# Moving two more batch-0 projection tiles under the tail of the layer-0 FFN, with the last FFN epilogue and rotary scratch re-homed in the attention work pool

A Trainium2 kernel in Tile, reviewed for correctness before it was run.

## The reference

~~~python
import numpy as np
import jax
import jax.numpy as jnp
def _softmax(x, axis=-1):
    return jax.nn.softmax(x, axis=axis)
def _gelu(x):
    return jax.nn.gelu(x, approximate=True)
def _silu(x):
    return jax.nn.silu(x)
def _sigmoid(x):
    return jax.nn.sigmoid(x)
def _layernorm(x, axis=-1, eps=1e-05):
    m = jnp.mean(x, axis=axis, keepdims=True)
    v = jnp.var(x, axis=axis, keepdims=True)
    return (x - m) / jnp.sqrt(v + eps)
def _scatter_add(tgt, idx, src, axis=0):
    return tgt.at[idx].add(src)
def _segment_sum(src, seg, n):
    return jax.ops.segment_sum(src, seg, n)
kernel_name = 'mk_sandwich_d2_jaxref_r4_a6207f'
def setup_inputs(seed: int=0):
    np.random.seed(seed)
    _w = jnp.asarray
    def _L0_attn_setup():
        import jax, jax.numpy as jnp
        import numpy as np
        import math
        EMBED_DIM = 512
        NUM_HEADS = 32
        GROUPS = 4
        HEAD_DIM = EMBED_DIM // NUM_HEADS
        HPG = NUM_HEADS // GROUPS
        key = jax.random.key(seed)
        k_x, k_wq, k_bq, k_wkv, k_bkv = jax.random.split(key, 5)
        B, L = (4, 1024)
        scale = 1.0 / math.sqrt(EMBED_DIM)
        return {'x': jax.random.normal(k_x, (B, L, EMBED_DIM), dtype=jnp.float32), 'Wq': jax.random.normal(k_wq, (EMBED_DIM, EMBED_DIM), dtype=jnp.float32) * scale, 'bq': jax.random.normal(k_bq, (EMBED_DIM,), dtype=jnp.float32) * 0.01, 'Wkv': jax.random.normal(k_wkv, (EMBED_DIM, 2 * HEAD_DIM * GROUPS), dtype=jnp.float32) * scale, 'bkv': jax.random.normal(k_bkv, (2 * HEAD_DIM * GROUPS,), dtype=jnp.float32) * 0.01}
    _L0_attn_in = _L0_attn_setup()
    def _L0_ffn_setup():
        import jax, jax.numpy as jnp
        import numpy as np
        EPS = 1e-08
        def _quantize(w):
            gamma = jnp.mean(jnp.abs(w))
            return jnp.clip(jnp.round(w / (gamma + EPS)), -1.0, 1.0)
        def _bitlinear(x, w):
            return jnp.matmul(x, _quantize(w).T)
        key = jax.random.key(seed)
        k1, k2, k3, k4 = jax.random.split(key, 4)
        d, h = (512, 1408)
        x = jax.random.normal(k1, (4, 512, d), dtype=jnp.float32)
        w1 = jax.random.normal(k2, (h, d), dtype=jnp.float32)
        w2 = jax.random.normal(k3, (h, d), dtype=jnp.float32)
        w3 = jax.random.normal(k4, (d, h), dtype=jnp.float32)
        return {'x': x, 'w1': w1, 'w2': w2, 'w3': w3}
    _L0_ffn_in = _L0_ffn_setup()
    def _L1_attn_setup():
        import jax, jax.numpy as jnp
        import numpy as np
        import math
        D_MODEL = 512
        N_HEADS = 16
        N_KV_HEADS = 4
        MAX_SEQ_LEN = 512
        ROPE_THETA = 10000.0
        DK = D_MODEL // N_HEADS
        B, T = (2, 512)
        def rope_tables(T, dk, theta, dtype=jnp.float32):
            pairs = jnp.arange(dk // 2, dtype=dtype)
            freqs = 1.0 / theta ** (2.0 * pairs / dk)
            pos = jnp.arange(T, dtype=dtype)
            angles = pos[:, None] * freqs[None, :]
            return (jnp.cos(angles), jnp.sin(angles))
        def apply_rope(t, cos, sin):
            te = t[..., 0::2]
            to = t[..., 1::2]
            oe = te * cos - to * sin
            oo = te * sin + to * cos
            return jnp.stack([oe, oo], axis=-1).reshape(t.shape)
        key = jax.random.key(seed)
        k1, k2, k3, k4 = jax.random.split(key, 4)
        s = 1.0 / math.sqrt(D_MODEL)
        x = jax.random.normal(k1, (B, T, D_MODEL), dtype=jnp.float32)
        q_w = jax.random.normal(k2, (D_MODEL, D_MODEL), dtype=jnp.float32) * s
        kv_w = jax.random.normal(k3, (2 * N_KV_HEADS * DK, D_MODEL), dtype=jnp.float32) * s
        c_w = jax.random.normal(k4, (D_MODEL, D_MODEL), dtype=jnp.float32) * s
        return {'x': x, 'q_w': q_w, 'kv_w': kv_w, 'c_w': c_w}
    _L1_attn_in = _L1_attn_setup()
    def _L1_ffn_setup():
        import jax, jax.numpy as jnp
        import numpy as np
        def _sparsify_2to4(h):
            B, S, I = h.shape
            g = h.reshape(B, S, I // 4, 4)
            a = jnp.abs(g)
            _, idx = jax.lax.top_k(a, 2)
            pos = jnp.arange(4)
            mask = (pos == idx[..., 0:1]) | (pos == idx[..., 1:2])
            return (g * mask.astype(g.dtype)).reshape(B, S, I)
        key = jax.random.key(seed)
        k1, k2, k3, k4 = jax.random.split(key, 4)
        B, S, H, I = (4, 512, 512, 2048)
        x = jax.random.normal(k1, (B, S, H), dtype=jnp.float32)
        w_gate = jax.random.normal(k2, (H, I), dtype=jnp.float32) / np.sqrt(H)
        w_up = jax.random.normal(k3, (H, I), dtype=jnp.float32) / np.sqrt(H)
        w_down = jax.random.normal(k4, (I, H), dtype=jnp.float32) / np.sqrt(I)
        return {'x': x, 'w_gate': w_gate, 'w_up': w_up, 'w_down': w_down}
    _L1_ffn_in = _L1_ffn_setup()
    _d = {'L0_attn_x': _L0_attn_in['x'], 'L0_attn_Wq': _L0_attn_in['Wq'], 'L0_attn_bq': _L0_attn_in['bq'], 'L0_attn_Wkv': _L0_attn_in['Wkv'], 'L0_attn_bkv': _L0_attn_in['bkv'], 'L0_ffn_w1': _L0_ffn_in['w1'], 'L0_ffn_w2': _L0_ffn_in['w2'], 'L0_ffn_w3': _L0_ffn_in['w3'], 'L1_attn_q_w': _L1_attn_in['q_w'], 'L1_attn_kv_w': _L1_attn_in['kv_w'], 'L1_attn_c_w': _L1_attn_in['c_w'], 'L1_ffn_w_gate': _L1_ffn_in['w_gate'], 'L1_ffn_w_up': _L1_ffn_in['w_up'], 'L1_ffn_w_down': _L1_ffn_in['w_down']}
    _x0 = _d['L0_attn_x']
    _d['L0_attn_x'] = jax.random.normal(jax.random.fold_in(jax.random.key(seed), 1), (2, 1024, 512), dtype=_x0.dtype)
    del _x0
    return _d
def reference(L0_attn_x, L0_attn_Wq, L0_attn_bq, L0_attn_Wkv, L0_attn_bkv, L0_ffn_w1, L0_ffn_w2, L0_ffn_w3, L1_attn_q_w, L1_attn_kv_w, L1_attn_c_w, L1_ffn_w_gate, L1_ffn_w_up, L1_ffn_w_down):
    def _L0_attn_ref(x, Wq, bq, Wkv, bkv):
        import jax, jax.numpy as jnp
        import numpy as np
        import math
        EMBED_DIM = 512
        NUM_HEADS = 32
        GROUPS = 4
        HEAD_DIM = EMBED_DIM // NUM_HEADS
        HPG = NUM_HEADS // GROUPS
        B, L, _ = x.shape
        q = (x @ Wq + bq).reshape(B, L, GROUPS, HPG, HEAD_DIM)
        kv = (x @ Wkv + bkv).reshape(B, L, GROUPS, 2, HEAD_DIM)
        k, v = (kv[:, :, :, 0], kv[:, :, :, 1])
        scores = jnp.einsum('blghd,blgd->blgh', q, k)[..., None] / math.sqrt(HEAD_DIM)
        attn = jax.nn.softmax(scores, axis=-1)
        out = attn * v[:, :, :, None, :]
        return out.reshape(B, L, EMBED_DIM)
    def _L0_ffn_ref(x, w1, w2, w3):
        import jax, jax.numpy as jnp
        import numpy as np
        EPS = 1e-08
        def _quantize(w):
            gamma = jnp.mean(jnp.abs(w))
            return jnp.clip(jnp.round(w / (gamma + EPS)), -1.0, 1.0)
        def _bitlinear(x, w):
            return jnp.matmul(x, _quantize(w).T)
        x1 = _bitlinear(x, w1)
        x2 = _bitlinear(x, w2)
        hidden = jax.nn.sigmoid(x1) * x2
        return _bitlinear(hidden, w3)
    def _L1_attn_ref(x, q_w, kv_w, c_w):
        import jax, jax.numpy as jnp
        import numpy as np
        import math
        D_MODEL = 512
        N_HEADS = 16
        N_KV_HEADS = 4
        MAX_SEQ_LEN = 512
        ROPE_THETA = 10000.0
        DK = D_MODEL // N_HEADS
        B, T = (2, 512)
        def rope_tables(T, dk, theta, dtype=jnp.float32):
            pairs = jnp.arange(dk // 2, dtype=dtype)
            freqs = 1.0 / theta ** (2.0 * pairs / dk)
            pos = jnp.arange(T, dtype=dtype)
            angles = pos[:, None] * freqs[None, :]
            return (jnp.cos(angles), jnp.sin(angles))
        def apply_rope(t, cos, sin):
            te = t[..., 0::2]
            to = t[..., 1::2]
            oe = te * cos - to * sin
            oo = te * sin + to * cos
            return jnp.stack([oe, oo], axis=-1).reshape(t.shape)
        Bx, Tx, _ = x.shape
        H, HKV, dk = (N_HEADS, N_KV_HEADS, DK)
        rep = H // HKV
        q = x @ q_w.T
        kv = x @ kv_w.T
        k, v = jnp.split(kv, 2, axis=-1)
        q = q.reshape(Bx, Tx, H, dk).transpose(0, 2, 1, 3)
        k = k.reshape(Bx, Tx, HKV, dk).transpose(0, 2, 1, 3)
        v = v.reshape(Bx, Tx, HKV, dk).transpose(0, 2, 1, 3)
        cos, sin = rope_tables(Tx, dk, ROPE_THETA, x.dtype)
        q = apply_rope(q, cos, sin)
        k = apply_rope(k, cos, sin)
        k_ctx = jnp.repeat(k, rep, axis=1)
        v_ctx = jnp.repeat(v, rep, axis=1)
        logits = jnp.einsum('bhqd,bhkd->bhqk', q, k_ctx) / math.sqrt(dk)
        row = jnp.arange(Tx)
        mask = jnp.where(row[None, :] > row[:, None], -jnp.inf, 0.0).astype(x.dtype)
        logits = logits + mask[None, None]
        probs = jax.nn.softmax(logits, axis=-1)
        out = jnp.einsum('bhqk,bhkd->bhqd', probs, v_ctx)
        out = out.transpose(0, 2, 1, 3).reshape(Bx, Tx, D_MODEL)
        return out @ c_w.T
    def _L1_ffn_ref(x, w_gate, w_up, w_down):
        import jax, jax.numpy as jnp
        import numpy as np
        def _sparsify_2to4(h):
            B, S, I = h.shape
            g = h.reshape(B, S, I // 4, 4)
            a = jnp.abs(g)
            _, idx = jax.lax.top_k(a, 2)
            pos = jnp.arange(4)
            mask = (pos == idx[..., 0:1]) | (pos == idx[..., 1:2])
            return (g * mask.astype(g.dtype)).reshape(B, S, I)
        h = jax.nn.silu(jnp.einsum('bsh,hi->bsi', x, w_gate)) * jnp.einsum('bsh,hi->bsi', x, w_up)
        h_sparse = _sparsify_2to4(h)
        return jnp.einsum('bsi,ih->bsh', h_sparse, w_down)
    x = L0_attn_x
    x = x + _layernorm(_L0_attn_ref(_layernorm(x, axis=-1), L0_attn_Wq, L0_attn_bq, L0_attn_Wkv, L0_attn_bkv), axis=-1)
    x = x + _layernorm(_L0_ffn_ref(_layernorm(x, axis=-1), L0_ffn_w1, L0_ffn_w2, L0_ffn_w3), axis=-1)
    x = x + _layernorm(_L1_attn_ref(_layernorm(x, axis=-1), L1_attn_q_w, L1_attn_kv_w, L1_attn_c_w), axis=-1)
    x = x + _layernorm(_L1_ffn_ref(_layernorm(x, axis=-1), L1_ffn_w_gate, L1_ffn_w_up, L1_ffn_w_down), axis=-1)
    return x
_drawn_inputs = setup_inputs
def setup_inputs(seed=0):
    import zlib
    import numpy as np
    out = dict(_drawn_inputs(seed))
    spreads = {}
    factors = {}
    for name, (base, spread) in spreads.items():
        noise = np.random.default_rng([zlib.crc32(name.encode()), seed]).standard_normal(out[name].shape)
        drawn = base * np.exp(spread * noise) if base else spread * noise
        out[name] = jnp.asarray(drawn.astype(out[name].dtype))
    for name, factor in factors.items():
        out[name] = (out[name] * factor).astype(out[name].dtype)
    return out
~~~

## The kernel before

This version passed the check below.

Parts that the change does not touch are left out, as marked.

~~~python
import math
from contextlib import ExitStack
import concourse.bass as bass
import concourse.tile as tile
from concourse import mybir
from concourse.masks import make_causal_mask, make_identity
from concourse._compat import with_exitstack
F32 = mybir.dt.float32
BF16 = mybir.dt.bfloat16
F32R = mybir.dt.float32r
I32 = mybir.dt.int32
AF = mybir.ActivationFunctionType
ALU = mybir.AluOpType
AX = mybir.AxisListType
PSUM = bass.MemoryType.PSUM
P = 128
GT = 4
EPS_LN = 1e-5
@with_exitstack
def two_layer_sandwich(
    ctx: ExitStack,
    tc: tile.TileContext,
# ... lines 23 to 41 left out
):
    nc = tc.nc
    B, T, D = x.shape
    NT = B * T // P
    NG = NT // GT
    TB = T // P
    DC = D // P
    GW = GT * P
    H0 = f0_w1.shape[1]
    HC = H0 // P
    FF = f1_wg.shape[1]
    NS = FF // (4 * P)
    xf = x.flatten_outer_dims().rearrange("(t p) d -> p t d", p=P)
    of = out.flatten_outer_dims().rearrange("(t p) d -> p t d", p=P)
    keep = ctx.enter_context(tc.tile_pool(name="keep", bufs=1))
    ps = ctx.enter_context(tc.tile_pool(name="ps", bufs=4, space=PSUM))
    n_o, n_ring = [0], [0]
    def ps_a(name):
        return ps.tile([P, 512], F32, tag="a", name=name)
    def ps_v(name):
        return ps.tile([P, 512], F32, tag="v", name=name, bufs=1)
    def ps_o(name):
# ... lines 64 to 66 left out
        return ps.tile([P, 512], F32, tag="o", name=name, bufs=3)
    def ring(name, dtype=F32, shape=(P, 512)):
        n_ring[0] += 1
        if (n_ring[0] - 1) % 7 % 2:
            return ps.tile(list(shape), dtype, tag="o", name=name, bufs=3)
        return ps.tile(list(shape), dtype, tag="a", name=name)
    bank = [ps_a]
    ident = keep.tile([P, P], F32, tag="ident", name="ident")
    make_identity(nc, ident)
    ones = keep.tile([P, P], F32, tag="ones", name="ones")
    nc.gpsimd.memset(ones, 1.0)
    eps_t = keep.tile([P, 1], F32, tag="eps", name="eps_t")
    nc.gpsimd.memset(eps_t, EPS_LN)
    warm = keep.tile([P, 1], F32, tag="warm", name="warm")
    nc.scalar.activation(warm, eps_t, AF.Sqrt)
    x_sb = keep.tile([P, NT, D], F32, tag="x", name="x_sb")
    aw_stack, l0_stack, p0_stack = ExitStack(), ExitStack(), ExitStack()
    p0 = p0_stack.enter_context(tc.tile_pool(name="p0", bufs=1, side="right"))
    w0 = l0_stack.enter_context(tc.tile_pool(name="w0", bufs=1))
    s0 = l0_stack.enter_context(tc.tile_pool(name="s0", bufs=2))
    wq0 = p0.tile([P, DC, D], F32, tag="wq0", name="wq0")
    nc.scalar.dma_start(out=wq0, in_=a0_wq.rearrange("(c p) f -> p c f", p=P))
    wkv0 = p0.tile([P, DC, P], F32, tag="wkv0", name="wkv0")
    nc.scalar.dma_start(out=wkv0, in_=a0_wkv.rearrange("(c p) f -> p c f", p=P))
    w1 = w0.tile([P, DC, H0], F32R, tag="w1", name="w1")
    w2 = w0.tile([P, DC, H0], F32R, tag="w2", name="w2")
    w3 = w0.tile([P, HC, D], F32R, tag="w3", name="w3")
    def big(name, dtype):
        return s0.tile([P, DC * H0], dtype, tag="raw", name=name)
# ... lines 96 to 109 left out
    bias = p0.tile([64, D + P], F32R, tag="bias", name="bias")
    ones_r = p0.tile([64, P], F32R, tag="ones_r", name="ones_r")
    braw = s0.tile([P, 2 * GW], F32, tag="hl", name="braw", bufs=4)[:64, : D + P]
    bhi = s0.tile([P, 2 * GW], F32R, tag="hl", name="bhi", bufs=4)[:64, : D + P]
# ... lines 114 to 125 left out
    def ln_stats(pool, srcs, name, roots=True):
        n = len(srcs)
        st = pool.tile([P, n, 6], F32, tag=f"st{n}", name=f"st_{name}")
        mv = pool.tile([P, n, 2], F32, tag=f"mv{n}", name=f"mv_{name}", bufs=4)
        rs = pool.tile([P, n], F32, tag=f"rs{n}", name=f"rs_{name}", bufs=4)
# ... lines 131 to 137 left out
        v = pool.tile([P, 2, n], F32, tag=f"nv{n}", name=f"nv_{name}", bufs=1)
        y = pool.tile([P, n], I32, tag=f"ny{n}", name=f"ny_{name}", bufs=1)
# ... lines 140 to 152 left out
    def minus_mean(pool, mv, rs, n):
        nb = pool.tile([P, n], F32, tag=f"nb{n}", name=f"nb{n}")
# ... lines 155 to 159 left out
    def ln_residual(pool, src, t, name):
        mv, rs = ln_stats(pool, [src], name)
        tmp = pool.tile([P, D], F32, tag="tmp", name=f"tmp_{name}")
        ln_apply(tmp, src, mv, rs, 0)
        nc.gpsimd.tensor_tensor(x_sb[:, t, :], x_sb[:, t, :], tmp, ALU.add)
    NGRP, HPG, HD = 4, 8, 16
    NA = NGRP * HPG
# ... lines 167 to 174 left out
    def l0_pre(t):
        xn = s0.tile([P, D], F32, tag="xn", name=f"xna_{t}")
# ... lines 177 to 179 left out
        xTs[t] = p0.tile([P, DC, P], F32, tag="xT", name=f"xT_{t}", bufs=2)
        nc.scalar.copy(xTs[t].rearrange("p c t -> p (c t)"), pt)
    def l0_post(t):
        xT = xTs.pop(t)
        pq, pkv = ps_a(f"pq0_{t}"), ps_a(f"pkv0_{t}")
        for pa, c0, n, w in ((pq, 0, D, wq0), (pkv, D, P, wkv0)):
            for c in range(DC):
                nc.tensor.matmul(pa[:, :n], xT[:, c, :], w[:, c, :], start=(c == 0), stop=False)
            nc.tensor.matmul(pa[:, :n], ones_r, bias[:, c0 : c0 + n], start=False, stop=True)
        kv = p0.tile([P, NGRP, 2, HD], F32, tag="kv", name=f"kv_{t}", bufs=NT - GT)
        nc.scalar.copy(kv.rearrange("p g s d -> p (g s d)"), pkv[:, :P])
        qk = p0.tile([P, NGRP, HPG, HD], F32, tag="qk", name=f"qk_{t}", bufs=2)
        nc.vector.tensor_tensor(
            qk, pq.rearrange("p (g h d) -> p g h d", g=NGRP, h=HPG),
            kv[:, :, 0, :].unsqueeze(2).to_broadcast(full), ALU.mult,
        )
        g, k = divmod(t, GT)
        if k == 0:
            scs[g] = p0.tile([P, GT * NA, 1], F32, tag="sc", name=f"sc_{g}", bufs=NG)
        nc.vector.tensor_reduce(
            scs[g][:, k * NA : (k + 1) * NA, 0], qk.rearrange("p g h d -> p (g h) d"),
            AX.X, ALU.add,
        )
        kvs[t] = kv
    def l0_softmax(g):
        sc = scs.pop(g)
        mx = p0.tile([P, GT * NA], F32, tag="mx", name=f"mx_{g}", bufs=1)
        nc.vector.tensor_reduce(mx, sc, AX.X, ALU.max)
        at = p0.tile([P, GT * NA, 1], F32, tag="at", name=f"at_{g}", bufs=1)
        nc.vector.tensor_tensor(at, sc, mx.unsqueeze(2), ALU.subtract)
        nc.scalar.activation(at, at, AF.Exp, scale=1.0 / math.sqrt(HD))
        sm = p0.tile([P, GT * NA], F32, tag="mx", name=f"sm_{g}", bufs=1)
        nc.vector.tensor_reduce(sm, at, AX.X, ALU.add)
        nc.vector.reciprocal(sm, sm)
        nc.vector.tensor_tensor(at, at, sm.unsqueeze(2), ALU.mult)
        return at
    def l0_values(g, at):
        x = Half()
        x.ao = []
        for k in range(GT):
            ao = p0.tile([P, D], F32, tag="ao", name=f"ao_{g}_{k}", bufs=GT)
# ... lines 221 to 227 left out
            x.ao.append(ao)
        x.mv, x.rs = ln_stats(s0, x.ao, f"ao_{g}")
        return x
    def l0_add(g, x):
        for k in range(GT):
            ln_apply(x.ao[k], x.ao[k], x.mv, x.rs, k)
            xt = x_sb[:, GT * g + k, :]
            nc.gpsimd.tensor_tensor(xt, xt, x.ao[k], ALU.add)
    class Half:
        pass
    NQC = H0
    def junk_tile(name):
        return s0.tile([P, 2, GW], F32, tag="hl", name=name, bufs=4).rearrange("p s t -> p (s t)").bitcast(BF16)
    def quant_sums(raw, name):
        part = s0.tile([P, DC], F32, tag="part", name=f"part_{name}")
# ... lines 243 to 248 left out
    def quant_limits(part, name, pt):
        nc.tensor.matmul(pt[:, :DC], ones, part, start=True, stop=True)
        tot = s0.tile([P, 1], F32, tag="tot", name=f"tot_{name}")
        nc.vector.tensor_reduce(tot, pt[:, :DC], AX.X, ALU.add)
        th = s0.tile([P, 2], F32, tag="th", name=f"th_{name}", bufs=3)
        half = 0.5 / (P * DC * NQC)
        nc.vector.tensor_scalar(th[:, 0:1], tot, half, 0.5e-8, ALU.mult, ALU.add)
        nc.vector.tensor_scalar(th[:, 1:2], th[:, 0:1], -1.0, None, ALU.mult)
        return th
# ... lines 258 to 265 left out
    def l0_xT_stats(g):
        x = Half()
        x.g = g
        x.mv, x.rs = ln_stats(s0, [x_sb[:, GT * g + k, :] for k in range(GT)], f"f0_{g}")
        x.T = big(f"xTg_{g}", F32R)[:, : 2 * DC * GW].rearrange("p (s c t) -> p s c t", s=2, c=DC)
        x.n = {}
        return x
    def l0_xT_norm(x, k):
        x.n[k] = s0.tile([P, D], F32, tag="xn", name=f"xnf_{x.g}_{k}")
# ... lines 275 to 285 left out
    def l0_hidden(g, hc, xT):
        cols = slice(hc * P, (hc + 1) * P)
        p1, p2 = ps_a(f"ph1_{g}_{hc}"), ps_a(f"ph2_{g}_{hc}")
        for pa, wt in ((p1, w1), (p2, w2)):
            for c in range(DC):
                for s in range(2):
                    nc.tensor.matmul(
                        pa, wt[:, c, cols], xT[:, s, c, :],
                        start=(c == 0 and s == 0), stop=(c == DC - 1 and s == 1),
                    )
        h = s0.tile([P, GW], F32, tag="h", name=f"h0_{g}_{hc}")
        nc.scalar.activation(h, p1, AF.Sigmoid)
        nc.vector.tensor_tensor(h, h, p2, ALU.mult)
        hl = s0.tile([P, 2, GW], F32R, tag="hl", name=f"hl0_{g}_{hc}", bufs=4)
        nc.scalar.copy(hl[:, 0, :], h)
        nc.gpsimd.tensor_tensor(hl[:, 1, :], h, hl[:, 0, :].bitcast(F32), ALU.subtract)
        return hl
    pos0 = {}
    def l0_out(g, hc, hl):
        if hc == 0:
            pos0[g] = [ps_o(f"po0_{g}_{k}") for k in range(GT)]
        for k in range(GT):
            for s in range(2):
                nc.tensor.matmul(
                    pos0[g][k], hl[:, s, k * P : (k + 1) * P], w3[:, hc, :],
                    start=(hc == 0 and s == 0), stop=(hc == HC - 1 and s == 1),
                )
        if hc == HC - 1:
            po = pos0.pop(g)
            mv, rs = ln_stats(s0, po, f"f0o_{g}")
            last = g == NG - 1
            if last:
                nb = minus_mean(s0, mv, rs, GT)
            for k in range(GT):
                tmp = s0.tile([P, D], F32, tag="xn", name=f"tmp_{g}_{k}")
                if last and k % 2:
                    nc.scalar.activation(
                        tmp, po[k], AF.Identity, scale=rs[:, k : k + 1], bias=nb[:, k : k + 1]
                    )
                else:
                    ln_apply(tmp, po[k], mv, rs, k)
                xt = x_sb[:, GT * g + k, :]
                eng = nc.vector if last and k % 2 else nc.gpsimd
                eng.tensor_tensor(xt, xt, tmp, ALU.add)
    NH, NKV, DK = 16, 4, 32
    REP = NH // NKV
    QK = D + NKV * DK
    NQ = T // GW
    dq = ctx.enter_context(
        tc.tile_pool(name="dq", bufs=B * NQ, space=bass.MemoryType.DRAM)
    )
    def transposed(src, pt, n=4):
        for c in range(n):
# ... lines 339 to 351 left out
    batches = {}
    def batch(b):
        if b not in batches:
            batches[b] = a1_start(b)
        return batches[b]
    def a1_stats(st, G):
        tiles = [x_sb[:, st.b * TB + G * GT + k, :] for k in range(GT)]
        mv, rs = ln_stats(aw, tiles, f"a1_{st.b}_{G}", roots=False)
        st.ln[G] = mv, rs, minus_mean(aw, mv, rs, GT)
    def project_parts(st, i, on_act=False):
        nm = f"{st.b}_{i}"
        h = Task()
        G, ig = divmod(i, GT)
        cols = slice(ig * P, (ig + 1) * P)
        def first():
            if ig == 0:
                st.d[G] = dq.tile([2, P, NKV + 1, GW], F32, tag="dq", name=f"dq_{nm}")
                if (st.b, G) == (0, 0):
                    st.v[G] = aw.tile([P, GT, NKV * DK], F32, tag="v0", name=f"v_{nm}")
                else:
                    st.v[G] = s1.tile([P, GT, NKV * DK], F32, tag="v", name=f"v_{nm}", bufs=3)
                if G not in st.ln:
                    a1_stats(st, G)
            mv, rs, nb = st.ln[G]
            xn = aw.tile([P, D], F32, tag="xn", name=f"xn1_{nm}")
            if on_act:
                nc.scalar.activation(
                    xn, x_sb[:, st.b * TB + i, :], AF.Identity, scale=rs[:, ig : ig + 1],
                    bias=nb[:, ig : ig + 1],
                )
            else:
                ln_apply(xn, x_sb[:, st.b * TB + i, :], mv, rs, ig)
            pt = bank[0](f"pxt_{nm}")
            transposed(xn, pt)
            h.xT = aw.tile([P, DC, P], F32, tag="xT", name=f"xT1_{nm}", bufs=2)
            nc.scalar.copy(h.xT.rearrange("p c t -> p (c t)"), pt)
        def second():
            pq = bank[0](f"pq1_{nm}")
            for c in range(DC):
                nc.tensor.matmul(
                    pq, h.xT[:, c, :], wq1[:, c, :], start=(c == 0), stop=(c == DC - 1)
                )
            pkv = bank[0](f"pkv1_{nm}")
            for c in range(DC):
                nc.tensor.matmul(
                    pkv[:, :256], h.xT[:, c, :], wkv1[:, c, :],
                    start=(c == 0), stop=(c == DC - 1),
                )
            nc.scalar.copy(st.v[G][:, ig, :], pkv[:, NKV * DK : 2 * NKV * DK])
            h.ra = aw.tile([P, NH + NKV, DK], F32, tag="ra", name=f"ra_{nm}", bufs=2)
            rb = aw.tile([P, NH + NKV, DK], F32, tag="rb", name=f"rb_{nm}")
            for h0, n, ps_qk, ct, sit in (
                (NH, NKV, pkv, cos_t, sin_t), (0, NH, pq, cosq_t, sinq_t)
            ):
                src = ps_qk[:, : n * DK].rearrange("p (h f) -> p h f", f=DK)
                ra_h, rb_h = h.ra[:, h0 : h0 + n, :], rb[:, h0 : h0 + n, :]
                nc.vector.tensor_tensor(
                    ra_h, src, ct[:, i, :].unsqueeze(1).to_broadcast([P, n, DK]), ALU.mult
                )
                half = [P, n, DK // 2]
                for par in range(2):
                    nc.vector.tensor_tensor(
                        rb_h[:, :, par::2], src[:, :, 1 - par :: 2],
                        sit[:, i, par::2].unsqueeze(1).to_broadcast(half), ALU.mult,
                    )
                nc.gpsimd.tensor_tensor(ra_h, ra_h, rb_h, ALU.add)
        def third():
            pq, pk = bank[0](f"pqT_{nm}"), bank[0](f"pkT_{nm}")
            ra = h.ra.rearrange("p h f -> p (h f)")
            transposed(ra[:, D:], pk, 1)
            transposed(ra, pq)
            hi, lo = [
                aw.tile([P, NKV + 1, P], F32R, tag=f"hl{n}", name=f"hl{n}_{nm}") for n in range(2)
            ]
            for pt, c0, c1 in ((pk, NKV, NKV + 1), (pq, 0, NKV)):
                src = pt[:, : (c1 - c0) * P].rearrange("p (c t) -> p c t", t=P)
                nc.scalar.copy(hi[:, c0:c1, :], src)
# ... lines 429 to 434 left out
    with tc.manual_schedule(engines={mybir.EngineType.PE}):
# ... lines 436 to 499 left out
            for _ in range(n):
                l0_out(*pend.pop(0))
        for g in range(NG):
            nxt = None
            for hc in range(HC):
                pend.append((g, hc, l0_hidden(g, hc, xs.T)))
                if g == 0 and hc == 0:
                    for c in range(DC):
                        quant_apply(w3, raw3, th3, c)
                if hc == HC - 1:
                    outs(2)
                elif hc != 2 and (g > 0 or hc > 2):
                    outs(1)
                if g + 1 < NG:
                    if hc == 2:
                        at = l0_softmax(g + 1)
                        ao = l0_values(g + 1, at)
                    if hc == 3:
                        l0_add(g + 1, ao)
# ... lines 519 to 521 left out
                        for k in (0, 1):
                            l0_xT_norm(nxt, 2 * (hc - 6) + k)
                    if hc in (7, 8):
                        ks = (2 * (hc - 7), 2 * (hc - 7) + 1)
                        l0_xT(nxt, ks, [ps_a(f"pt_f{g + 1}_{k}") for k in ks])
                else:
                    if hc == 0:
                        for G in range(NQ):
                            a1_stats(batch(0), G)
                        parts = [project_parts(batch(0), i) for i in range(GT)]
                    if 1 <= hc <= 2 * GT:
                        if hc % 2:
                            parts[hc // 2][0]()
                            if hc > 1:
                                parts[hc // 2 - 1][2]()
                        else:
                            parts[hc // 2 - 1][1]()
                    elif hc == 2 * GT + 1:
                        parts[GT - 1][2]()
                        done[0] = GT
                if g == NG - 2 and hc == 4:
                    p0_stack.close()
                    aw = aw_stack.enter_context(tc.tile_pool(name="aw", bufs=1, side="right"))
                    wq1 = aw.tile([P, DC, D], F32, tag="wq1", name="wq1")
                    wkv1 = aw.tile([P, DC, 256], F32, tag="wkv1", name="wkv1")
                    nc.sync.dma_start(out=wq1, in_=a1_wq.rearrange("(c p) f -> p c f", p=P))
                    nc.sync.dma_start(out=wkv1, in_=a1_wkv.rearrange("(c p) f -> p c f", p=P))
                    cos_t = aw.tile([P, TB, 32], F32, tag="cos", name="cos_t")
                    sin_t = aw.tile([P, TB, 32], F32, tag="sin", name="sin_t")
                    nc.sync.dma_start(out=cos_t, in_=rope_cos.rearrange("(t p) f -> p t f", p=P))
                    nc.sync.dma_start(out=sin_t, in_=rope_sin.rearrange("(t p) f -> p t f", p=P))
                    cosq_t = aw.tile([P, TB, 32], F32, tag="cosq", name="cosq_t")
                    sinq_t = aw.tile([P, TB, 32], F32, tag="sinq", name="sinq_t")
                    nc.sync.dma_start(out=cosq_t, in_=ropeq_cos.rearrange("(t p) f -> p t f", p=P))
                    nc.sync.dma_start(out=sinq_t, in_=ropeq_sin.rearrange("(t p) f -> p t f", p=P))
            xs = nxt
        outs(len(pend))
    l0_stack.close()
    at_stack = ExitStack()
    wc_pool = at_stack.enter_context(tc.tile_pool(name="wc", bufs=1))
    s1 = at_stack.enter_context(tc.tile_pool(name="s1", bufs=2))
    wc1 = wc_pool.tile([P, DC, D], F32, tag="wc1", name="wc1")
    nc.sync.dma_start(out=wc1, in_=a1_wc.rearrange("(c p) f -> p c f", p=P))
    identb = wc_pool.tile([P, P], BF16, tag="identb", name="identb")
    nc.vector.tensor_copy(identb, ident)
    cmaskb = wc_pool.tile([P, P], BF16, tag="cmaskb", name="cmaskb")
    cmask = s1.tile([P, D], F32, tag="xn", name="cmask", bufs=1)[:, :P]
    make_causal_mask(nc, cmask, mask_val=-3.0e38)
    nc.vector.tensor_copy(cmaskb, cmask)
    onesb = wc_pool.tile([P, P], BF16, tag="onesb", name="onesb")
    nc.gpsimd.memset(onesb, 1.0)
    pms = []
    for k in range(2):
        pm = wc_pool.tile([P, GT, REP, DK], BF16, tag=f"pm{k}", name=f"pm{k}")
        nc.gpsimd.memset(pm, 0.0)
        pms.append(pm)
    n_pm = 0
    def in_pieces(m, name):
# ... lines 580 to 582 left out
        r1 = s1.tile([P, GT, REP], F32, tag="r1", name=f"r1_{name}")
# ... lines 584 to 588 left out
    def pieces_T(pm, name):
        pt = ring(f"pmt_{name}", BF16, (P, GT, P))
        for ii in range(GT):
            nc.tensor.transpose(pt[:, ii, :], pm[:, ii, :, :].rearrange("p r f -> p (r f)"), identb)
        mT = s1.tile([P, GW], BF16, tag="mT", name=f"mT_{name}")
        nc.scalar.copy(mT, pt.rearrange("p i t -> p (i t)"))
        return mT
    def load_q(tk):
        tk.q = s1.tile([P, REP, GW], F32, tag="q4", name=f"q4_{tk.nm}", bufs=4)
        src = tk.st.d[tk.Q][:, :, tk.g, :].rearrange("s (r d) t -> s d r t", r=REP)
        for blk in range(4):
            nc.sync.dma_start(out=tk.q[blk * DK : (blk + 1) * DK], in_=src[blk % 2])
    def load_k(st, G):
        st.k[G] = s1.tile([P, NKV, GW], F32, tag="k4", name=f"k4_{st.b}_{G}", bufs=3)
        src = st.d[G][:, :, NKV, :].rearrange("s (g d) t -> s d g t", g=NKV)
        for blk in range(4):
            nc.sync.dma_start(out=st.k[G][blk * DK : (blk + 1) * DK], in_=src[blk // 2])
    def score_step(tk, ii, ch, heads):
        st, g, i = tk.st, tk.g, GT * tk.Q + ii
        k0 = ch * GW
        k1 = min(k0 + GW, (i + 1) * P)
        w = k1 - k0
        for r in heads:
            pa = ring(f"psc_{tk.nm}_{ii}_{ch}_{r}")
            nc.tensor.matmul(
                pa[:, :w], tk.q.bitcast(F32R)[:, r, ii * P : (ii + 1) * P],
                st.k[ch].bitcast(F32R)[:, g, :w],
                start=True, stop=True,
            )
            if k1 == (i + 1) * P:
                nc.tensor.matmul(
                    pa[:, w - P : w], identb, cmaskb, start=False, stop=True,
                    skip_group_check=True,
                )
            mx = tk.mx[:, ii, r, ch : ch + 1]
            nc.vector.tensor_reduce(mx, pa[:, :w], AX.X, ALU.max, negate=True)
            junk = s1.tile(
                [P, GW], BF16, tag="junk", name=f"junk_{tk.nm}_{ii}_{ch}_{r}", bufs=1
            )
            nc.scalar.activation(
                junk[:, :w], pa[:, :w], AF.Exp, bias=mx, accum_out=tk.sm[:, ii, r, ch : ch + 1]
            )
    LN2, R2 = math.log(2.0), math.sqrt(2.0)
    def minus_log(v, m, name):
        def tmp(tag, dtype=F32):
            return s1.tile([P, GT, REP], dtype, tag=tag, name=f"{tag}_{name}", bufs=1)
        vi = v.bitcast(I32)
        e, f = tmp("lge", I32), tmp("lgf", I32)
        ef, z, z2, p = tmp("lgw"), tmp("lgz"), tmp("lgy"), tmp("lgp")
        nc.vector.tensor_scalar(e, vi, 23, None, ALU.logical_shift_right)
        nc.vector.tensor_scalar(
            f, vi, 0x7FFFFF, 0x3F800000, ALU.bitwise_and, ALU.bitwise_or
        )
        fr = f.bitcast(F32)
        nc.vector.tensor_scalar(ef, e, -LN2, 126.5 * LN2, ALU.mult, ALU.add)
        nc.vector.tensor_scalar(z, fr, R2, None, ALU.add)
        nc.vector.reciprocal(z, z)
        nc.vector.scalar_tensor_tensor(z, fr, R2, z, ALU.subtract, ALU.mult)
        nc.vector.tensor_tensor(z2, z, z, ALU.mult)
        nc.vector.tensor_scalar(p, z2, 1.0 / 9.0, 1.0 / 7.0, ALU.mult, ALU.add)
        nc.vector.tensor_tensor(p, p, z2, ALU.mult)
        nc.vector.scalar_tensor_tensor(p, p, 1.0 / 5.0, z2, ALU.add, ALU.mult)
        nc.vector.scalar_tensor_tensor(p, p, 1.0 / 3.0, z2, ALU.add, ALU.mult)
        nc.vector.scalar_tensor_tensor(p, p, 1.0, z, ALU.add, ALU.mult)
        nc.vector.scalar_tensor_tensor(ef, p, -2.0, ef, ALU.mult, ALU.add)
        nc.vector.tensor_tensor(ef, ef, m, ALU.add)
        return ef
    def shifts(tk):
        m, sm = tk.mx[:, :, :, 0], tk.sm[:, :, :, 0]
        if tk.Q > 0:
            n = tk.Q + 1
            m = s1.tile([P, GT, REP], F32, tag="mfin", name=f"mfin_{tk.nm}")
            nc.vector.tensor_reduce(m, tk.mx[:, :, :, :n], AX.X, ALU.min)
            d = s1.tile([P, GT, REP, n], F32, tag="md", name=f"md_{tk.nm}")
# ... lines 663 to 667 left out
            sm = s1.tile([P, GT, REP], F32, tag="sfin", name=f"sfin_{tk.nm}")
            nc.vector.tensor_reduce(sm, d, AX.X, ALU.add)
        tk.pm = in_pieces(minus_log(sm, m, tk.nm), tk.nm)
    def maxima_T(tk):
        tk.mT = pieces_T(tk.pm, tk.nm)
    def prob_step(tk, j):
        st, g = tk.st, tk.g
        jj = j - GT * tk.Q
        c0 = max(jj, 0) * P
        pas = [ring(f"pst_{tk.nm}_{j}_{r}") for r in range(REP)]
        for r in range(REP):
            nc.tensor.matmul(
                pas[r][:, c0:],
                st.k[j // GT].bitcast(F32R)[:, g, (j % GT) * P : (j % GT + 1) * P],
                tk.q.bitcast(F32R)[:, r, c0:], start=True, stop=False,
            )
        for r in range(REP):
            rows = slice(DK * r, DK * r + DK)
            nc.tensor.matmul(
                pas[r][:, c0:], onesb[rows, :], tk.mT[rows, c0:], start=False, stop=True
            )
        for pr in range(2):
            p = s1.tile([P, 2, GW], F32, tag="pT", name=f"pT_{tk.nm}_{j}_{pr}", bufs=4)
            for e in range(2):
                nc.scalar.activation(p[:, e, c0:], pas[2 * pr + e][:, c0:], AF.Exp)
            if jj >= 0:
                nc.gpsimd.affine_select(
                    out=p[:, :, c0 : c0 + P], in_=p[:, :, c0 : c0 + P],
                    compare_op=ALU.is_ge, fill=0.0, base=0,
# ... lines 697 to 699 left out
    def value_step(tk, j):
        st, g = tk.st, tk.g
        c0 = max(j - GT * tk.Q, 0) * P
        last = GT * tk.Q + GT - 1
        if j == 0:
            tk.po = ps_v(f"po_{tk.nm}")
        for r in range(REP):
            nc.tensor.matmul(
                tk.po[DK * r : DK * r + DK, c0:], st.v[j // GT][:, j % GT, g * DK : (g + 1) * DK],
                tk.pT[j, r // 2][:, r % 2, c0:], start=(j == 0), stop=(j == last),
            )
        del tk.pT[j, 0], tk.pT[j, 1]
        if j == last:
            if g == 0:
                st.oT[tk.Q] = s1.tile([P, NKV, GW], F32, tag="oT", name=f"oT_{tk.nm}", bufs=1)
            nc.vector.tensor_copy(st.oT[tk.Q][:, g, :], tk.po)
    def output_parts(st, Q):
        def part(ii):
            nm = f"{st.b}_{Q}_{ii}"
            py = ring(f"py_{nm}")
            for c in range(DC):
                nc.tensor.matmul(
                    py, st.oT[Q][:, c, ii * P : (ii + 1) * P], wc1[:, c, :],
                    start=(c == 0), stop=(c == DC - 1),
                )
            mv, rs = ln_stats(s1, [py], f"y_{nm}", roots=False)
            xt = x_sb[:, st.b * TB + GT * Q + ii, :]
            tmp = s1.tile([P, D], F32, tag="xn", name=f"tmpy_{nm}", bufs=1)
            ln_apply(tmp, py, mv, rs, 0)
            nc.gpsimd.tensor_tensor(xt, xt, tmp, ALU.add)
        return [lambda ii=ii: part(ii) for ii in range(GT)]
    tasks = []
    for b in range(B):
        for Q in range(NQ):
            for g in range(NKV):
                tk = Task()
                tk.b, tk.Q, tk.g, tk.n, tk.nm = b, Q, g, len(tasks), f"{b}_{Q}_{g}"
                tk.pT = {}
                tasks.append(tk)
    due = {}
    def later(step, parts, apart=1):
        for k, f in enumerate(parts):
            due.setdefault(step + k * apart, []).append(f)
    w1a = None
# ... lines 744 to 746 left out
    def load_gate_up(pool, S):
        cols = slice(S * 4 * P, (S + 1) * 4 * P)
        for d, src, n in ((wg, wgv, "wg"), (wu, wuv, "wu")):
            d[S] = pool.tile([P, DC, 4 * P], F32, tag=f"{n}{S}", name=f"{n}{S}")
            nc.sync.dma_start(out=d[S], in_=src[:, :, cols])
    loaded = [0]
    def finish(b, i):
        done[b] = i + 1
    def load_upto(n):
        while loaded[0] < min(n, len(tasks)):
            tk = tasks[loaded[0]]
            tk.st = batch(tk.b)
            if done.get(tk.b, 0) < GT * (tk.Q + 1):
                return
# ... lines 761 to 764 left out
    with tc.manual_schedule(engines={mybir.EngineType.PE}):
        s_steps = [
            (tk, ii, ch)
            for tk in tasks for ii in range(GT) for ch in range(tk.Q + 1)
        ]
        t_steps = [(tk, j) for tk in tasks for j in range(GT * tk.Q + GT)]
# ... lines 771 to 776 left out
        def scores_up_to(n, step, between=lambda: None):
            nonlocal pos
            while pos < min(n, len(s_steps)):
                tk, ii, ch = s_steps[pos]
                if ii == 0 and ch == 0:
                    load_upto(tk.n + 2)
                    assert loaded[0] > tk.n
                    tk.mx = s1.tile([P, GT, REP, NQ], F32, tag="mxs", name=f"mxs_{tk.nm}", bufs=3)
                    tk.sm = s1.tile([P, GT, REP, NQ], F32, tag="sms", name=f"sms_{tk.nm}", bufs=3)
                score_step(tk, ii, ch, range(0, 2))
                between()
                score_step(tk, ii, ch, range(2, REP))
                pos += 1
                if pos == s_end[tk.n]:
                    shifts(tk)
                    later(first[tk.n] - 1, [lambda tk=tk: maxima_T(tk)])
        RATE = 4.0 / 3.0
        def wanted(step):
            return max(
                math.ceil(
                    s_end[tk.n]
                    - RATE * max(0, first[tk.n] - min(5, 3 + tk.n // 2) - step)
                )
                for tk in tasks
            )
        load_upto(2)
        parts = [project_parts(batch(0), i, on_act=True) for i in range(GT, 2 * GT)]
        parts[0][0]()
        for i in range(GT):
            parts[i][1]()
            if i + 1 < GT:
                parts[i + 1][0]()
            if i == 1:
                bank[0] = ring
            if i > 1:
                scores_up_to(i - 1, -2)
            parts[i][2]()
            finish(0, GT + i)
        scores_up_to(s_end[0], -2)
        scores_up_to(wanted(-1), -1)
        for f in due.pop(-1):
            f()
        n1 = first[NQ * NKV]
        begins = [(1, i, 4 + i * (n1 - 20) // TB) for i in range(TB)]
        for b, i, at in begins:
            hold = []
            def begin(b=b, i=i, hold=hold):
                hold.extend(project_parts(batch(b), i))
                hold[0]()
            def end(b=b, i=i, hold=hold):
                hold[2]()
                finish(b, i)
            later(at, [begin, lambda hold=hold: hold[1](), end])
        f1_first = Task()
        def f1_begin():
            nonlocal w1a
            aw_stack.close()
            w1a = ctx.enter_context(tc.tile_pool(name="w1a", bufs=1, side="right"))
            load_gate_up(w1a, 0)
            f1_first.xT = w1a.tile([P, DC, GW], F32, tag="xT0", name="xTg1_0")
            f1_first.mv, f1_first.rs = ln_stats(s1, [x_sb[:, k, :] for k in range(GT)], "f1_0", roots=False)
        def f1_tile(k):
            xn = s1.tile([P, D], F32, tag="xn", name=f"xnf1_{k}", bufs=1)
            ln_apply(xn, x_sb[:, k, :], f1_first.mv, f1_first.rs, k)
            pt = ring(f"ptf1_{k}")
            transposed(xn, pt)
            nc.scalar.copy(
                f1_first.xT[:, :, k * P : (k + 1) * P],
                pt.rearrange("p (c t) -> p c t", c=DC),
            )
        later(len(t_steps) - 3 * GT * NQ, [f1_begin])
        for k in range(GT):
            later(len(t_steps) - GT * NQ + k, [lambda k=k: f1_tile(k)])
        prev = []
        def values(step):
            if len(prev) < 2 and step < len(t_steps):
                return
            ptk, pj = prev.pop(0)
            value_step(ptk, pj)
            if pj == GT * ptk.Q + GT - 1 and ptk.g == NKV - 1:
                later(step + 1, output_parts(ptk.st, ptk.Q))
        for step, (tk, j) in enumerate(t_steps):
# ... lines 859 to 861 left out
            def between():
                while waiting:
                    waiting.pop()()
            scores_up_to(wanted(step), step, between)
            between()
            for f in due.pop(step, []):
# ... lines 868 to 874 left out
    w1b = ctx.enter_context(tc.tile_pool(name="w1b", bufs=1))
    s2 = ctx.enter_context(tc.tile_pool(name="s2", bufs=2))
    for S in range(1, NS):
        load_gate_up(w1b, S)
    wd = w1b.tile([P, NS * 4, D], F32, tag="wd", name="wd")
# ... lines 880 to 882 left out
    def f1_hidden(g, S, xT):
        nm = f"{g}_{S}"
        h = s2.tile([P, 4, GW], F32, tag=f"h{S}", name=f"h1_{nm}", bufs=1)
        ab = s2.tile([P, 4, GW], F32, tag="ab", name=f"ab_{nm}", bufs=1)
        for j in range(4):
            cols = slice(j * P, (j + 1) * P)
            pg, pu = ring(f"pg1_{nm}_{j}"), ring(f"pu1_{nm}_{j}")
            for pa, wt in ((pg, wg[S]), (pu, wu[S])):
                for c in range(DC):
# ... lines 892 to 894 left out
            sg = s2.tile([P, GW], F32, tag="sg", name=f"sg1_{nm}_{j}")
# ... lines 896 to 899 left out
        g1 = s2.tile([P, 3, GW], BF16, tag="g1", name=f"g1_{nm}", bufs=1)
        g2 = s2.tile([P, 2, GW], BF16, tag="g2", name=f"g2_{nm}", bufs=1)
        g3 = s2.tile([P, GW], BF16, tag="g3", name=f"g3_{nm}", bufs=1)
# ... lines 903 to 905 left out
        sa = s2.tile([P, 2, GW], BF16, tag="sa", name=f"sa_{nm}", bufs=1)
        sb = s2.tile([P, 2, GW], BF16, tag="sb", name=f"sb_{nm}", bufs=1)
        nc.vector.tensor_tensor(sa, g1[:, 0:2, :], g2, ALU.add)
        nc.vector.tensor_tensor(sb, g1[:, 1:3, :], g2, ALU.add)
        nc.vector.tensor_tensor(sa[:, 0, :], sa[:, 0, :], g3, ALU.add)
        nc.vector.tensor_tensor(sa[:, 1, :], sa[:, 1, :], g1[:, 0, :], ALU.subtract)
        nc.vector.tensor_tensor(sb[:, 0, :], g1[:, 2, :], sb[:, 0, :], ALU.subtract)
        nc.vector.tensor_tensor(sb[:, 1, :], sb[:, 1, :], g3, ALU.add)
        for j, (s, lim, op) in enumerate((
            (sa[:, 0, :], 2.0, ALU.is_ge), (sa[:, 1, :], 1.0, ALU.is_ge),
# ... lines 916 to 918 left out
        return h
    def f1_out(g, k, hs, po):
        t = GT * g + k
        for S in range(NS):
            for j in range(4):
                nc.tensor.matmul(
                    po, hs[S][:, j, k * P : (k + 1) * P], wd[:, 4 * S + j, :],
                    start=(S == 0 and j == 0), stop=(S == NS - 1 and j == 3),
                )
        ln_residual(s2, po, t, f"f1_{g}_{k}")
        nc.sync.dma_start(out=of[:, t, :], in_=x_sb[:, t, :])
    def f1_xT(g):
        xT = s2.tile([P, DC, GW], F32, tag="xTg", name=f"xTg1_{g}", bufs=1)
        tiles = [x_sb[:, GT * g + k, :] for k in range(GT)]
        mv, rs = ln_stats(s2, tiles, f"f1_{g}")
        for k in range(GT):
            xn = s2.tile([P, D], F32, tag="xn", name=f"xnf1_{g}_{k}")
            ln_apply(xn, tiles[k], mv, rs, k)
            pt = ring(f"ptf1_{g}_{k}")
            transpose4(xn, pt)
            nc.scalar.copy(
                xT[:, :, k * P : (k + 1) * P], pt.rearrange("p (c t) -> p c t", c=DC)
            )
        return xT
    xT = f1_first.xT
    for g in range(NG):
        hs = [f1_hidden(g, S, xT) for S in range(NS)]
        for k in range(GT):
            f1_out(g, k, hs, ring(f"po1_{g}_{k}"))
            if k == 1 and g + 1 < NG:
                xT = f1_xT(g + 1)
# ... lines 950 to 953 left out
):
# ... lines 955 to 991 left out
    for name, a in ins.items():
        arrays[f"in_{name}"] = a
        args.append(
            nc.dram_tensor(f"in_{name}", a.shape, mybir.dt.from_np(a.dtype), kind="ExternalInput").ap()
        )
    shape = tuple(np.shape(L0_attn_x))
    args.append(nc.dram_tensor("out", shape, F32, kind="ExternalOutput").ap())
# ... lines 999 to 1003 left out
~~~

## The change

The change fills the tensor engine at the end of the layer-0 FFN by running the projections of tiles 4 and 5 of batch 0 there, instead of after the FFN pools close. To do so, V for batch 0 moves into `aw`, and the rotary scratch for Q shares the two-slot `xn` ring with the normalised rows. The last FFN group's statistics, shift and temporaries also come from `aw`, so that `s0` is free earlier. The score step's `junk` scratch gets three buffers, and the last residual adds all go to GpSimd.

~~~diff
--- before.py
+++ after.py
@@ -311,23 +311,23 @@
                     start=(hc == 0 and s == 0), stop=(hc == HC - 1 and s == 1),
                 )
         if hc == HC - 1:
             po = pos0.pop(g)
-            mv, rs = ln_stats(s0, po, f"f0o_{g}")
             last = g == NG - 1
+            pool = aw if last else s0
+            mv, rs = ln_stats(pool, po, f"f0o_{g}")
             if last:
-                nb = minus_mean(s0, mv, rs, GT)
+                nb = minus_mean(aw, mv, rs, GT)
             for k in range(GT):
-                tmp = s0.tile([P, D], F32, tag="xn", name=f"tmp_{g}_{k}")
+                tmp = pool.tile([P, D], F32, tag="xn", name=f"tmp_{g}_{k}", bufs=2)
                 if last and k % 2:
                     nc.scalar.activation(
                         tmp, po[k], AF.Identity, scale=rs[:, k : k + 1], bias=nb[:, k : k + 1]
                     )
                 else:
                     ln_apply(tmp, po[k], mv, rs, k)
                 xt = x_sb[:, GT * g + k, :]
-                eng = nc.vector if last and k % 2 else nc.gpsimd
-                eng.tensor_tensor(xt, xt, tmp, ALU.add)
+                nc.gpsimd.tensor_tensor(xt, xt, tmp, ALU.add)
     NH, NKV, DK = 16, 4, 32
     REP = NH // NKV
     QK = D + NKV * DK
     NQ = T // GW
@@ -365,16 +365,14 @@
         cols = slice(ig * P, (ig + 1) * P)
         def first():
             if ig == 0:
                 st.d[G] = dq.tile([2, P, NKV + 1, GW], F32, tag="dq", name=f"dq_{nm}")
-                if (st.b, G) == (0, 0):
-                    st.v[G] = aw.tile([P, GT, NKV * DK], F32, tag="v0", name=f"v_{nm}")
-                else:
-                    st.v[G] = s1.tile([P, GT, NKV * DK], F32, tag="v", name=f"v_{nm}", bufs=3)
+                pool = aw if st.b == 0 else s1
+                st.v[G] = pool.tile([P, GT, NKV * DK], F32, tag="v", name=f"v_{nm}", bufs=NQ)
                 if G not in st.ln:
                     a1_stats(st, G)
             mv, rs, nb = st.ln[G]
-            xn = aw.tile([P, D], F32, tag="xn", name=f"xn1_{nm}")
+            xn = aw.tile([P, D], F32, tag="xn", name=f"xn1_{nm}", bufs=2)
             if on_act:
                 nc.scalar.activation(
                     xn, x_sb[:, st.b * TB + i, :], AF.Identity, scale=rs[:, ig : ig + 1],
                     bias=nb[:, ig : ig + 1],
@@ -398,14 +396,18 @@
                     start=(c == 0), stop=(c == DC - 1),
                 )
             nc.scalar.copy(st.v[G][:, ig, :], pkv[:, NKV * DK : 2 * NKV * DK])
             h.ra = aw.tile([P, NH + NKV, DK], F32, tag="ra", name=f"ra_{nm}", bufs=2)
-            rb = aw.tile([P, NH + NKV, DK], F32, tag="rb", name=f"rb_{nm}")
-            for h0, n, ps_qk, ct, sit in (
-                (NH, NKV, pkv, cos_t, sin_t), (0, NH, pq, cosq_t, sinq_t)
+            rbs = [
+                aw.tile([P, NKV, DK], F32, tag="rbk", name=f"rbk_{nm}"),
+                aw.tile([P, D], F32, tag="xn", name=f"rbq_{nm}", bufs=2)
+                .rearrange("p (h f) -> p h f", f=DK),
+            ]
+            for h0, n, ps_qk, ct, sit, rb_h in (
+                (NH, NKV, pkv, cos_t, sin_t, rbs[0]), (0, NH, pq, cosq_t, sinq_t, rbs[1])
             ):
                 src = ps_qk[:, : n * DK].rearrange("p (h f) -> p h f", f=DK)
-                ra_h, rb_h = h.ra[:, h0 : h0 + n, :], rb[:, h0 : h0 + n, :]
+                ra_h = h.ra[:, h0 : h0 + n, :]
                 nc.vector.tensor_tensor(
                     ra_h, src, ct[:, i, :].unsqueeze(1).to_broadcast([P, n, DK]), ALU.mult
                 )
                 half = [P, n, DK // 2]
@@ -505,8 +507,12 @@
                 pend.append((g, hc, l0_hidden(g, hc, xs.T)))
                 if g == 0 and hc == 0:
                     for c in range(DC):
                         quant_apply(w3, raw3, th3, c)
+                if g == NG - 1 and hc == HC - 1:
+                    parts[GT][1]()
+                    parts[GT + 1][0]()
+                    parts[GT + 1][1]()
                 if hc == HC - 1:
                     outs(2)
                 elif hc != 2 and (g > 0 or hc > 2):
                     outs(1)
@@ -527,9 +533,9 @@
                 else:
                     if hc == 0:
                         for G in range(NQ):
                             a1_stats(batch(0), G)
-                        parts = [project_parts(batch(0), i) for i in range(GT)]
+                        parts = [project_parts(batch(0), i, on_act=i > GT + 1) for i in range(TB)]
                     if 1 <= hc <= 2 * GT:
                         if hc % 2:
                             parts[hc // 2][0]()
                             if hc > 1:
@@ -538,8 +544,9 @@
                             parts[hc // 2 - 1][1]()
                     elif hc == 2 * GT + 1:
                         parts[GT - 1][2]()
                         done[0] = GT
+                        parts[GT][0]()
                 if g == NG - 2 and hc == 4:
                     p0_stack.close()
                     aw = aw_stack.enter_context(tc.tile_pool(name="aw", bufs=1, side="right"))
                     wq1 = aw.tile([P, DC, D], F32, tag="wq1", name="wq1")
@@ -622,9 +629,9 @@
                 )
             mx = tk.mx[:, ii, r, ch : ch + 1]
             nc.vector.tensor_reduce(mx, pa[:, :w], AX.X, ALU.max, negate=True)
             junk = s1.tile(
-                [P, GW], BF16, tag="junk", name=f"junk_{tk.nm}_{ii}_{ch}_{r}", bufs=1
+                [P, GW], BF16, tag="junk", name=f"junk_{tk.nm}_{ii}_{ch}_{r}", bufs=3
             )
             nc.scalar.activation(
                 junk[:, :w], pa[:, :w], AF.Exp, bias=mx, accum_out=tk.sm[:, ii, r, ch : ch + 1]
             )
@@ -799,20 +806,22 @@
                 )
                 for tk in tasks
             )
         load_upto(2)
-        parts = [project_parts(batch(0), i, on_act=True) for i in range(GT, 2 * GT)]
-        parts[0][0]()
-        for i in range(GT):
-            parts[i][1]()
-            if i + 1 < GT:
-                parts[i + 1][0]()
-            if i == 1:
-                bank[0] = ring
-            if i > 1:
-                scores_up_to(i - 1, -2)
+        for i in (GT, GT + 1):
             parts[i][2]()
-            finish(0, GT + i)
+            finish(0, i)
+        parts[GT + 2][0]()
+        parts[GT + 2][1]()
+        bank[0] = ring
+        parts[GT + 3][0]()
+        parts[GT + 3][1]()
+        scores_up_to(1, -2)
+        parts[GT + 2][2]()
+        finish(0, GT + 2)
+        scores_up_to(2, -2)
+        parts[GT + 3][2]()
+        finish(0, GT + 3)
         scores_up_to(s_end[0], -2)
         scores_up_to(wanted(-1), -1)
         for f in due.pop(-1):
             f()
~~~

## The check

The check is the build for the chip, then a run in the instruction-level simulator with its race detector on. The run must end, and the outputs must be finite and agree with the reference within bounds. The ways it can end:

A. it passes
B. a data race: two accesses to the same memory (SBUF, PSUM or DRAM) that nothing orders, a PSUM bank conflict among them
C. a semaphore race: a wait that different increments can meet, or an increment or clear that is not ordered with a wait and can change what the wait sees
D. deadlock or hang: instructions wait on each other for ever, whether the build finds the cycle, the simulator stops, or the run times out
E. NaN or inf turns up in an output or on the way
F. wrong values: finite, but they differ from the reference by more than the check allows
G. a read of memory that was never written or still holds another tile's data, or an access out of bounds
H. the build refuses the kernel: no space, an operand or instruction that the hardware rules do not allow, or a check of the builder such as low-precision accumulation
I. the chip stops the program with an error

## The review, before the run

Sizes: T=1024, so NT=16, NG=4, GT=4, TB=8, NQ=2, HC=11.

**V tiles.** Batch 0 now has two `v` tiles in `aw` and batch 1 has two in `s1`, each with `bufs=NQ`. `f1_begin` closes `aw` at step 96-24=72. Batch 0's last probability step is 47, and its values trail by one step. Batch-1 projections end by about step 31. Safe.

**Names and scope.** `aw` is bound at g=2, hc=4, before its use at g=3. `s1` is not touched for batch 0. `parts` covers all eight tiles and stays bound afterwards. Safe.

**PE order and PSUM.** `parts[4][0]` runs at hc=9; `parts[4][1]`, `parts[5][0]` and `parts[5][1]` run at hc=10. They use `ps_a` banks, which are evacuated by ACT and DVE. `ra` and `xT` have two slots each. `parts[4][2]` and `parts[5][2]` come before `parts[6][1]`, so two `ra` tiles suffice.

**Space.** `aw` gains about 2 KiB: `xn` +2048, `v` +2048, `rb` 2560 replaced by `rbk` 512. My sum of the visible pools late in the FFN is near 211.7 kB, against about 213 kB usable on the SBUF page of the Trainium skill. It is tight but appears to fit.

**Statistics in `aw`.** `mv4` and `rs4` have `bufs=4`, so groups (0,0), (0,1) and the FFN epilogue can all be live. `st4` has one slot but dies after aggregation. Safe.

**The shift tile `nb4`.** This place deserves the least trust. `minus_mean` allocates `pool.tile([P, n], F32, tag=f"nb{n}", name=f"nb{n}")` with no `bufs`. In `s0` that means two slots, but `aw` is opened with `bufs=1`. The tag `nb4` in `aw` is now first written in this order:

1. `a1_stats(batch(0), 0)` at g=3, hc=0. Parts 0 to 3 have `on_act` false, so this tile is never read and its slot frees at once.
2. `a1_stats(batch(0), 1)`, just after. Its readers are the parts with `on_act=i > GT + 1`, namely 6 and 7. Both run their `first()` after the FFN loop.
3. `nb = minus_mean(aw, mv, rs, GT)` in `l0_out(3, 10)`, called from the final `outs(len(pend))`. This precedes `parts[GT + 2][0]()`.

Tile 3 needs the only slot, so it waits until the activations that write `xn1_0_6` and `xn1_0_7` have read tile 2.

Those activations write tiles of tag `xn` in `aw`. The epilogue now puts `tmp_3_0` to `tmp_3_3` in that same tag. These come earlier in code order, and first writes within a tag keep that order. `tmp_3_1` and `tmp_3_3` are written by `nc.scalar.activation(tmp, po[k], AF.Identity, ..., bias=nb[:, k : k + 1])`, which reads tile 3.

The cycle is therefore:
- `nb` of the epilogue waits for the release of `nb` of (0,1).
- That release waits for `xn1_0_6` and `xn1_0_7`.
- Those wait in tag `xn` behind `tmp_3_1`.
- `tmp_3_1` waits for `nb` of the epilogue.

A second `xn` slot does not help, because the order of first writes is what binds. Reordering ready work does not help either, since nothing in the cycle is ready. The old code had the epilogue's `nb` and `tmp` in `s0`, so neither ring was shared. Giving `nb` two or more slots in `aw` would open the cycle.

**Numerics.** The arithmetic is unchanged apart from engine choice: parts 4 and 5 use `ln_apply` instead of the ACT form, and the adds move to GpSimd. `rbq` viewed as `[P, 16, 32]` matches the old slice, and both parities are written before the add.

**Races.** Tile's dependency tracking covers the tiles concerned, and no manual semaphore is in the change.

Chances: A 6%, B 1%, C 1%, D 85%, E 1%, F 1%, G 1%, H 4%, I 0%.

Forecast: D

## The result

The version deadlocked.

~~~text
DeadlockException: Deadlock detected!
Tile nb4_2886 (needed by I-2887, InstTensorScalarPtr from kernel.py::155) is waiting for a slot of tag 'nb4' (without tag= or offset=, a tile's tag is its name) of pool 'aw' (bufs=1); all of that tag's slots are held by nb4_2256.
If the tiles on a line above must be live at the same time, raise bufs= for their tag or give some of them another tag.
  line 1008, in kernel: with tile.TileContext(nc) as tc:
~~~

## The repair

A later version passed the same check. Against the failing version:

~~~diff
--- before.py
+++ after.py
@@ -145,19 +145,19 @@
             nc.vector.tensor_tensor(v[:, 1, :], rs, rs, ALU.mult)
             nc.vector.tensor_tensor(v[:, 1, :], v[:, 1, :], v[:, 0, :], ALU.mult)
             nc.vector.scalar_tensor_tensor(rs, v[:, 1, :], 1.5, rs, ALU.add, ALU.mult)
         return mv, rs
     def ln_apply(dst, src, mv, rs, k):
         nc.vector.tensor_scalar(
             dst, src, mv[:, k, 0:1], rs[:, k : k + 1], ALU.subtract, ALU.mult
         )
     def minus_mean(pool, mv, rs, n):
-        nb = pool.tile([P, n], F32, tag=f"nb{n}", name=f"nb{n}")
+        nb = pool.tile([P, n], F32, tag=f"nb{n}", name=f"nb{n}", bufs=4)
         nc.vector.scalar_tensor_tensor(nb, mv[:, :, 0], -1.0, rs, ALU.mult, ALU.mult)
         return nb
     def transpose4(src, pt):
         for c in range(4):
             nc.tensor.transpose(pt[:, c * P : (c + 1) * P], src[:, c * P : (c + 1) * P], ident)
     def ln_residual(pool, src, t, name):
         mv, rs = ln_stats(pool, [src], name)
         tmp = pool.tile([P, D], F32, tag="tmp", name=f"tmp_{name}")
         ln_apply(tmp, src, mv, rs, 0)
~~~

## Why

**The lines.** `minus_mean` allocates `nb = pool.tile([P, n], F32, tag=f"nb{n}", name=f"nb{n}")` with no `bufs`, so it takes its pool's count. `s0` is opened with `bufs=2`, `aw` with `bufs=1`. The change moved the last FFN epilogue's call to `nb = minus_mean(aw, mv, rs, GT)`. That put it in the one-slot ring that `a1_stats` already uses through `minus_mean(aw, mv, rs, GT)`. Both calls have n = 4, hence the tag `nb4`.

**Code order of that tag in `aw`.**
1. At g=3, hc=0, the loop over `range(NQ)` calls `a1_stats(batch(0), 0)`. Parts 0 to 3 have `on_act` false and use `ln_apply`, so nothing reads this tile and its slot frees after the write.
2. The next trip calls `a1_stats(batch(0), 1)`. With `on_act=i > GT + 1`, its readers are the activations of parts 6 and 7. Both `first()` calls stand after the FFN loop.
3. The epilogue's `nb` is made in `l0_out` for g=3, hc=10. In code order this is after tile 2 and before `parts[GT + 2][0]()`.

So tile 2 holds the slot and tile 3 waits. This fits the message: `nb4_2886` waits on `nb4_2256`, pool `aw`, `bufs=1`. Line 155 is the line after the allocation in `minus_mean`. The gap between the two numbers also fits, since tiles 1 and 2 are made in adjacent trips.

**Why the wait never ends.** Tile 2 is released only after the activations that write `xn1_0_6` and `xn1_0_7`. Those tiles have tag `xn` in `aw`, and the change put the epilogue's `tmp` tiles in the same tag, earlier in code order. First writes within a tag keep that order. `tmp_3_1` and `tmp_3_3` are written by `nc.scalar.activation(tmp, po[k], AF.Identity, ..., bias=nb[:, k : k + 1])`, which reads tile 3. Tile 3 waits for tile 2, tile 2 for `xn1_0_6`, `xn1_0_6` for `tmp_3_1`, and `tmp_3_1` for tile 3.

Before the change the epilogue's `nb` and `tmp` were in `s0`, so neither ring was shared with the projections.

**The repair.** One line changes: `bufs=4` on the tile in `minus_mean`. The rest of the hunk is context. Tile 3 is the third of the tag in `aw`, so it gets a slot without waiting for tile 2, and the first link of the cycle is gone. The fifth tile, from batch 1's second `a1_stats`, finds a slot free, since tile 1 gave its own up long before.

This is a cure, because tiles 2 and 3 really are live together. The count now equals the `bufs=4` that `ln_stats` gives `mv` and `rs`, which travel with `nb`. By the count above two slots would also do, because tile 1 frees at once; not run.

**Not settled.** The tool prints only the slot wait, not the other links. The path through `xn` is read from the code. Whether the build would still deadlock with the epilogue's `tmp` in another tag is not run.

## On a chip

The kernel stops at the build, so no program reaches a chip and nothing there hangs or goes wrong. This rests on the tool's message, which is raised on leaving `with tile.TileContext(nc) as tc:`; no chip run is shown. The checker's objection is not spurious, since one slot cannot hold two shifts that are both still to be read.

## The review in hindsight

The review named the tag, the pool, the holder and the waiter as the tool later did. The deciding step was to notice that `minus_mean` has "no `bufs`", so that moving the call from `s0` to `aw` cut the slots from two to one. It then listed the three allocations of `nb4` in code order with their readers. Finding that the readers of the second tile, parts 6 and 7, come after the third allocation gave the wait.

It also did not stop at "a slot is busy". It followed the release to `xn` and found the epilogue's own `tmp` tiles ahead in that tag, which closes the cycle. The repair it suggested, "two or more slots", agrees with the `bufs=4` that passed.

No real flaw shows. Its space estimate was offered as tight and cannot be checked from the lines printed, but the repaired version, with slightly more space in use, passed.

## What to carry to other kernels

When a call is moved to another pool, look up every tile that its helpers allocate without `bufs`, because those inherit the new pool's count. Then list all first writes of that tag in the new pool in code order, with the last reader of each. If a reader of an earlier tile stands after a later allocation, follow what that reader itself waits for. A second ring shared by the same two pieces of code can turn a mere wait into a cycle.
